# A change to a kernel

A Trainium2 kernel in raw Bass. Each change is traced through the code before it is run; then its result is given, and at the end why.

## The inputs

From the reference program:

~~~python
kernel_name = 'mk_cond_seq_d2_seqx_r2_79ede9'
~~~

The reference program's inputs, by name, type and shape:

~~~text
x: float32 [64, 128, 512]
cond_2048: float32 [64, 1024]
mask_BxSx1_fk1: float32 [64, 128, 1]
mask_BxS_ff1: float32 [64, 128]
L0_cond_ln_w: float32 [512]
L0_cond_ln_b: float32 [512]
L0_cond_Wq: float32 [512, 512]
L0_cond_bq: float32 [512]
L0_cond_Wk: float32 [512, 512]
L0_cond_bk: float32 [512]
L0_cond_Wv: float32 [512, 512]
L0_cond_bv: float32 [512]
L0_cond_W_emb: float32 [1024, 1024]
L0_cond_b_emb: float32 [1024]
L0_cond_ln2_w: float32 [512]
L0_cond_ln2_b: float32 [512]
L0_cond_W_out: float32 [512, 512]
L0_cond_b_out: float32 [512]
L1_cond_norm_w: float32 [512]
L1_cond_norm_b: float32 [512]
L1_cond_q_w: float32 [512, 512]
L1_cond_q_b: float32 [512]
L1_cond_k_w: float32 [512, 512]
L1_cond_k_b: float32 [512]
L1_cond_v_w: float32 [512, 512]
L1_cond_v_b: float32 [512]
L1_cond_emb_w: float32 [1024, 1024]
L1_cond_emb_b: float32 [1024]
L1_cond_sb_norm_w: float32 [512]
L1_cond_sb_norm_b: float32 [512]
L1_cond_out_w: float32 [512, 512]
L1_cond_out_b: float32 [512]
~~~

## The kernel

This version passes the check below. Parts that the changes do not touch are left out, as marked.

~~~python
# ... lines 1 to 4 stand in the diff
F32R = mybir.dt.float32r
ALU = mybir.AluOpType
ACT = mybir.ActivationFunctionType
AX_X = mybir.AxisListType.X
P = 128
PAIR = 2
RING = 3
RB = 64
BIG = -1000000.0
EPS = 1e-5
ROW_MASK = 96
ROW_SHIFT = 98
K_SCORE = 98
K_SHIFTED = 99
def seq(per, pair, k):
    return pair * per + k
def f32(ap):
    return ap.bitcast(F32)
def build(nc, T, out):
    x_d, cond_d = T["x"], T["cond_2048"]
    B, S, D = x_d.shape
    TE = cond_d.shape[1]
    NP = B // PAIR
    C = D // P
    H0, H1 = 8, 16
    HC = H1 // C
    D0, D1 = D // H0, D // H1
# ... lines 32 to 36 left out
    with root:
        def sem(name):
            return root.enter_context(nc.semaphore(name))
        def sb(ctx, name, shape, dt=F32):
            return ctx.enter_context(nc.sbuf_tensor(name, shape, dt))
        ps = [root.enter_context(nc.psum_tensor(f"bank{i}", [P, 512], F32)) for i in range(8)]
        w_hi = sb(root, "w_hi", [P, 4, C, D], F32R)
        w_lo = sb(root, "w_lo", [P, 4, C, D], F32R)
        ident = sb(root, "ident", [P, P])
        ones = sb(root, "ones", [RB, P], F32R)
        bias_rows = sb(root, "bias_rows", [RB, 3, D], F32R)
# ... lines 48 to 67 left out
        setup_common(nc, T, sem, sb, ps, ident, ones, half_gain, half_shift, vec, vec_rows, n_vec, vcol,
                     mask_col, mask_hi, mask_lo, mask_d, eps, neg_half, B, D, C, KE)
        with ExitStack() as ctx:
            key_bias = sb(ctx, "key_bias", [P, D], F32R)
            mask_rows = sb(ctx, "mask_rows", [P, B * P], F32R)
            setup_weights(nc, 0, [("L0_cond_Wq", "L0_cond_bq"), ("L0_cond_Wk", "L0_cond_bk"),
                                  ("L0_cond_Wv", "L0_cond_bv"), ("L0_cond_W_out", "L0_cond_b_out")],
                          "L0_cond_ln_w", "L0_cond_ln_b", T, sem, sb, ps, w_hi, w_lo, bias_rows, vec, vec_rows,
                          vcol, D, C, key_bias=key_bias)
            layer0(nc, ctx, sem, sb, ps, x_d, x1_d, w_hi, w_lo, ident, ones, bias_rows, key_bias, mask_rows,
                   half_gain, half_shift, mask_col, mask_hi, mask_lo, eps, neg_half, B, NP, D, C, H0, D0)
        with ExitStack() as ctx:
            qk_bias = sb(ctx, "qk_bias", [P, 2, C])
            setup_weights(nc, 1, [("L1_cond_q_w", "L1_cond_q_b"), ("L1_cond_k_w", "L1_cond_k_b"),
                                  ("L1_cond_v_w", "L1_cond_v_b"), ("L1_cond_out_w", "L1_cond_out_b")],
                          "L1_cond_norm_w", "L1_cond_norm_b", T, sem, sb, ps, w_hi, w_lo, bias_rows, vec, vec_rows,
                          vcol, D, C, qk_bias=qk_bias)
            layer1(nc, ctx, sem, sb, ps, x1_d, out, w_hi, w_lo, ident, ones, bias_rows, qk_bias,
                   half_gain, half_shift, mask_col, mask_d, eps, neg_half, B, NP, D, C, HC, H1, D1)
def setup_common(nc, T, sem, sb, ps, ident, ones, half_gain, half_shift, vec, vec_rows, n_vec, vcol,
                 mask_col, mask_hi, mask_lo, mask_d, eps, neg_half, B, D, C, KE):
    with ExitStack() as ctx:
# ... lines 90 to 118 left out
        def _(sp):
# ... lines 120 to 128 left out
        def _(pool):
# ... lines 130 to 135 left out
            nc.gpsimd.memset(f32(ones[:]), 1.0).then_inc(consts_ready, 1)
        @block.scalar
        def _(act):
            act.wait_ge(small_in, 16 * len(loads))
            nc.scalar.activation(cond_tanh[:], cond[:], ACT.Tanh, scale=0.5).then_inc(tanh_ready, 1)
# ... lines 141 to 148 left out
        def _(dve):
            dve.wait_ge(small_in, 16 * len(loads))
            nc.vector.tensor_scalar(cond_half[:], cond[:], 0.5, None, ALU.mult).then_inc(cond_step, 1)
            nc.vector.tensor_scalar(mask_term[:], mask_in[:], -1.0, 1.0, ALU.mult, ALU.add).then_inc(mask_step, 1)
            dve.wait_ge(mask_step, 1)
            nc.vector.tensor_scalar(mask_term[:], mask_term[:], BIG, None, ALU.mult).then_inc(mask_step, 1)
# ... lines 155 to 167 left out
            nc.vector.scalar_tensor_tensor(cond_silu[:], cond_tanh[:], 1.0, cond_half[:], ALU.add,
                                           ALU.mult).then_inc(cond_step, 1)
            dve.wait_ge(vec_ready, 1)
            for n, pre in enumerate((("L0_cond_b_emb", "L0_cond_ln2_w", "L0_cond_ln2_b"),
# ... lines 172 to 174 left out
                for c in range(C):
                    nc.vector.tensor_scalar(one_scale[:, n, c, :], ps[4 + n][:, c * B:(c + 1) * B], vcol(be, c),
                                            1.0, ALU.add, ALU.add)
                    last = nc.vector.tensor_scalar(shift[:, n, c, :], ps[4 + n][:, (C + c) * B:(C + c + 1) * B],
                                                   vcol(be, C + c), None, ALU.add)
                last.then_inc(emb_step, 1)
                dve.wait_ge(emb_step, 3 * n + 1)
                for c in range(C):
                    nc.vector.tensor_scalar(half_gain[:, n, c, :], one_scale[:, n, c, :], vcol(gw, c), 0.5,
                                            ALU.mult, ALU.mult)
                    last = nc.vector.scalar_tensor_tensor(shift[:, n, c, :], one_scale[:, n, c, :], vcol(gb, c),
                                                          shift[:, n, c, :], ALU.mult, ALU.add)
                last.then_inc(emb_step, 1)
                dve.wait_ge(emb_step, 3 * n + 2)
                nc.vector.tensor_scalar(half_shift[:, n], shift[:, n], 0.5, None, ALU.mult).then_inc(emb_step, 1)
        @block.tensor
        def _(pe):
# ... lines 192 to 210 left out
def setup_weights(nc, layer, mats, lnw, lnb, T, sem, sb, ps, w_hi, w_lo, bias_rows, vec, vec_rows, vcol, D, C,
                  key_bias=None, qk_bias=None):
    with ExitStack() as ctx:
        raw = [sb(ctx, f"raw{layer}_{n}", [P, C, D]) for n in range(4)]
        bias_in = sb(ctx, f"bias_in{layer}", [1, 4, D])
        bias_f = sb(ctx, f"bias_f{layer}", [1, 4, D])
        raw_in = [sem(f"raw_in{layer}_{n}") for n in range(4)]
# ... lines 218 to 226 left out
        def _(sp):
# ... lines 228 to 232 left out
        def _(pool):
            nc.gpsimd.memset(f32(bias_rows[:]), 0.0).then_inc(cleared, 1)
# ... lines 235 to 240 left out
        def _(pe):
# ... lines 242 to 254 left out
        def _(act):
            for n in range(4):
                act.wait_ge(folded, n + 1)
                nc.scalar.activation(w_hi[:, n], raw[n][:], ACT.Copy).then_inc(split, 1)
        @block.vector
        def _(dve):
            dve.wait_ge(bias_loaded, 64)
            dve.wait_ge(cleared, 3 if key_bias is not None else 1)
            done = 0
            for n in range(4):
                dve.wait_ge(raw_in[n], 16)
                if qk_bias is not None and n < 2:
                    dve.wait_ge(bias_ps, n + 1)
                    r = vec_rows[mats[n][1]][0]
                    nc.vector.tensor_tensor(qk_bias[:, n, :], ps[n][:, 0:C], vec[:, r:r + C], ALU.add)
                else:
                    if n < 3:
                        dve.wait_ge(bias_ps, n + 1)
                        nc.vector.tensor_tensor(bias_f[:, n, :], ps[n][0:1, :], bias_in[:, n, :],
                                                ALU.add).then_inc(bias_step, 1)
                    else:
                        nc.vector.tensor_copy(bias_f[:, n, :], bias_in[:, n, :]).then_inc(bias_step, 1)
                    hi, lo = ((key_bias[0:1, :], key_bias[32:33, :]) if n == 1 else
                              (bias_rows[0:1, rows_of[n], :], bias_rows[32:33, rows_of[n], :]))
                    done += 1
                    dve.wait_ge(bias_step, done)
                    nc.vector.tensor_copy(hi, bias_f[:, n, :]).then_inc(bias_step, 1)
                    done += 1
                    dve.wait_ge(bias_step, done)
                    nc.vector.tensor_tensor(lo, bias_f[:, n, :], f32(hi), ALU.subtract)
                for c in range(C):
                    if n < 3:
                        last = nc.vector.tensor_scalar(raw[n][:, c, :], raw[n][:, c, :], vcol(lnw, c), None, ALU.mult)
                if n < 3:
                    last.then_inc(folded, 1)
                else:
                    nc.vector.tensor_copy(raw[n][:], raw[n][:]).then_inc(folded, 1)
                dve.wait_ge(split, n + 1)
                nc.vector.tensor_tensor(w_lo[:, n], raw[n][:], f32(w_hi[:, n]), ALU.subtract)
def project_rows(nc, w_hi, w_lo, m, a_hi, a_lo, b, bank, C, ones, bias):
    yield nc.tensor.matmul(bank[:, :], ones[:], bias, start=True, stop=False)
    for c in range(C):
        yield nc.tensor.matmul(bank[:, :], a_hi[:, c, b, :], w_hi[:, m, c, :], start=False, stop=False)
        yield nc.tensor.matmul(bank[:, :], a_lo[:, c, b, :], w_hi[:, m, c, :], start=False, stop=False)
        yield nc.tensor.matmul(bank[:, :], a_hi[:, c, b, :], w_lo[:, m, c, :], start=False, stop=(c == C - 1))
def project_features(nc, w_hi, w_lo, m, f, a_hi, a_lo, dst, C, first):
    fs = slice(f * P, (f + 1) * P)
    for c in range(C):
        nc.tensor.matmul(dst, w_hi[:, m, c, fs], a_hi[:, c], start=(first and c == 0), stop=False)
        nc.tensor.matmul(dst, w_hi[:, m, c, fs], a_lo[:, c], start=False, stop=False)
        last = nc.tensor.matmul(dst, w_lo[:, m, c, fs], a_hi[:, c], start=False, stop=(c == C - 1))
    return last
def run(steps):
    last = None
# ... lines 309 to 314 stand in the diff
        body(i, False, True, False)
    body(NP - 2, False, False, False)
    body(NP - 1, False, False, True)
def layer0(nc, ctx, sem, sb, ps, x_d, x1_d, w_hi, w_lo, ident, ones, bias_rows, key_bias, mask_rows,
           half_gain, half_shift, mask_col, mask_hi, mask_lo, eps, neg_half, B, NP, D, C, H, DH):
    Q, K, V, O = range(4)
    BQ, BV, BO = range(3)
    HB = 2
    DV = P + 1
    DY = P + HB
    xr = sb(ctx, "xr", [P, RING, PAIR, D])
    xn = sb(ctx, "xn", [P, PAIR, D])
    xT_hi = sb(ctx, "xT_hi", [P, C, PAIR, P], F32R)
    xT_lo = sb(ctx, "xT_lo", [P, C, PAIR, P], F32R)
    k_neg = sb(ctx, "k_neg", [P, C, PAIR])
    k_exp = sb(ctx, "k_exp", [P, C, PAIR, P])
    q_max = sb(ctx, "q_max", [P, PAIR, H])
    q_exp = sb(ctx, "q_exp", [P, PAIR, D])
    qT = sb(ctx, "qT", [P, PAIR, C, P])
    k_rows = sb(ctx, "k_rows", [P, PAIR, C, P])
    v = sb(ctx, "v", [P, PAIR, C, DV])
    k_sum = sb(ctx, "k_sum", [P, PAIR, C])
    q_sum = sb(ctx, "q_sum", [P, PAIR, H])
    att = sb(ctx, "att", [P, PAIR, C, DY])
    z = sb(ctx, "z", [P, PAIR, D])
    g = sb(ctx, "g", [P, PAIR, C, P])
# ... lines 341 to 353 left out
    gains = sb(ctx, "gains", [P, 2, C, PAIR])
    mask_now = sb(ctx, "mask_now", [P, PAIR])
    seen = sb(ctx, "seen", [P, 1])
    s = {n: sem("l0_" + n) for n in (
        "preset", "rows_preset", "rows_in", "masks", "x_in", "stats", "var", "var_eps", "rstd", "xn", "xT_ps", "xT_hi", "xT_lo",
        "kT_ps", "k_neg", "k_exp", "q_ps", "q_max", "q_less", "q_exp", "v_ps", "v", "q_tr", "k_tr", "qT", "k_rows",
        "att_ps", "k_sum", "att", "y_ps", "q_sum", "y", "y_stats", "y_var", "y_var_eps", "y_rstd", "z", "z_ps", "gains",
        "g", "tanh", "silu", "h_hi", "h_lo", "o_ps", "x1", "stored")}
    block = ctx.enter_context(nc.Block())
    @block.sync
    def _(sp):
# ... lines 365 to 368 left out
        def load(pair, slot):
            sp.dma_start(xr[:, slot], x_d[bass.ds(pair * PAIR, PAIR)].rearrange("b t d -> t b d")).then_inc(s["x_in"], 16)
# ... lines 371 to 386 left out
    def _(pool):
        nc.gpsimd.memset(f32(mask_rows[:]), 1.0).then_inc(s["rows_preset"], 1)
        def inverse_root(n, var, e, to, var_eps_sem, rstd_sem, pair):
            nc.gpsimd.tensor_tensor(e[:], var[:, :, 1], eps[:], ALU.add).then_inc(var_eps_sem, 1)
            pool.wait_ge(var_eps_sem, seq(1, pair, 1))
            nc.gpsimd.tensor_tensor(to[:], e[:], neg_half[:], ALU.pow).then_inc(rstd_sem, 1)
        def end(prev):
            pool.wait_ge(s["y_var"], seq(1, prev, 1))
            inverse_root(0, mv_y, ve_y, rstd_y, s["y_var_eps"], s["y_rstd"], prev)
            nc.gpsimd.tensor_copy(gains[:, 0], half_gain[:, 0, :, bass.ds(prev * PAIR, PAIR)])
            nc.gpsimd.tensor_copy(gains[:, 1], half_shift[:, 0, :, bass.ds(prev * PAIR, PAIR)]).then_inc(s["gains"], 1)
        def norm(pair):
            pool.wait_ge(s["var"], seq(1, pair, 1))
            inverse_root(1, mv, ve, rstd, s["var_eps"], s["rstd"], pair)
# ... lines 401 to 417 left out
    def _(dve):
# ... lines 419 to 423 left out
        def row_stats(pair, slot):
            dve.wait_ge(s["x_in"], seq(16, pair, 16) if not isinstance(pair, int) or pair > 0 else 32)
            for b in range(PAIR):
                nc.vector.bn_stats(stats[:, b], xr[:, slot, b]).then_inc(s["stats"], 1)
            dve.wait_ge(s["stats"], seq(PAIR, pair, PAIR))
# ... lines 429 to 432 left out
        def norm(pair, slot):
            dve.wait_ge(s["rstd"], seq(1, pair, 1))
            for b in range(PAIR):
                nc.vector.tensor_scalar(xn[:, b], xr[:, slot, b], mv[:, b, 0:1], rstd[:, b:b + 1], ALU.subtract,
                                        ALU.mult).then_inc(s["xn"], 1)
        def x_low(pair, banks):
            for b in range(PAIR):
                dve.wait_ge(s["xT_hi"], seq(PAIR, pair, b + 1))
                nc.vector.tensor_tensor(xT_lo[:, :, b, :], banks[b][:, :].rearrange("p (c t) -> p c t", c=C),
                                        f32(xT_hi[:, :, b, :]), ALU.subtract).then_inc(s["xT_lo"], 1)
        def end_norm(prev):
            dve.wait_ge(s["y_rstd"], seq(1, prev, 1))
            for b in range(PAIR):
                nc.vector.tensor_scalar(z[:, b], z[:, b], mv_y[:, b, 0:1], rstd_y[:, b:b + 1], ALU.subtract,
                                        ALU.mult).then_inc(s["z"], 1)
        def end_gate(prev):
            dve.wait_ge(s["gains"], seq(1, prev, 1))
            for b in range(PAIR):
                dve.wait_ge(s["z_ps"], seq(PAIR, prev, b + 1))
                for c in range(C):
                    last = nc.vector.tensor_scalar(g[:, b, c, :], ps[6 + b][:, c * P:(c + 1) * P],
                                                   gains[:, 0, c, b:b + 1], gains[:, 1, c, b:b + 1], ALU.mult, ALU.add)
                last.then_inc(s["g"], 1)
            for b in range(PAIR):
                dve.wait_ge(s["tanh"], seq(PAIR, prev, b + 1))
                nc.vector.scalar_tensor_tensor(hs[:, b], th[:, b], 1.0, g[:, b], ALU.add,
                                               ALU.mult).then_inc(s["silu"], 1)
        def end_add(prev, slot):
            if isinstance(prev, int) and prev > 0:
                dve.wait_ge(s["stored"], seq(16 * PAIR, prev - 1, 16 * PAIR))
            for b in range(PAIR):
                dve.wait_ge(s["o_ps"], seq(PAIR, prev, b + 1))
                nc.vector.tensor_tensor(x1[:, b], ps[b][:, :], xr[:, slot, b], ALU.add).then_inc(s["x1"], 1)
# ... lines 466 to 471 left out
        def query_shift(i, b):
            q3 = ps[2 + b][:, :].rearrange("p (h d) -> p h d", h=H)
# ... lines 474 to 476 left out
            nc.vector.tensor_tensor(q_exp[:, b].rearrange("p (h d) -> p h d", h=H), q3,
                                    q_max[:, b].unsqueeze(2).broadcast_to([P, H, DH]),
# ... lines 479 to 484 left out
        def weights_of(i):
            for b in range(PAIR):
                banks = ((0, 1), (6, 7))[b]
                dve.wait_ge(s["att_ps"], seq(PAIR, i, b + 1))
                for j in range(2):
                    a = ps[banks[j]][:, 0:2 * DV].rearrange("p (c d) -> p c d", c=2)
# ... lines 491 to 493 left out
                for j in range(2):
                    a = ps[banks[j]][:, 0:2 * DV].rearrange("p (c d) -> p c d", c=2)
                    for r in range(2):
                        rows, cols = slice(64 * r, 64 * r + 64), slice(64 * r, 64 * r + 64)
                        last = nc.vector.tensor_tensor(
                            att[rows, b, 2 * j:2 * j + 2, cols], a[rows, :, cols],
                            k_sum[rows, b, 2 * j:2 * j + 2].unsqueeze(2).broadcast_to([64, 2, 64]), ALU.mult)
                last.then_inc(s["att"], 1)
        def outputs(i):
            for b in range(PAIR):
                banks = ((4, 5), (2, 3))[b]
                dve.wait_ge(s["y_ps"], seq(PAIR, i, b + 1))
                for j in range(2):
                    a = ps[banks[j]][:, 0:2 * DY].rearrange("p (c d) -> p c d", c=2)
# ... lines 508 to 511 left out
                for j in range(2):
                    a = ps[banks[j]][:, 0:2 * DY].rearrange("p (c d) -> p c d", c=2)
                    for c in range(2):
                        last = nc.vector.tensor_tensor(
# ... lines 516 to 518 left out
                            ALU.mult)
# ... lines 520 to 530 left out
        def body(i, first, more, last):
# ... lines 532 to 538 left out
            if not first:
                end_gate(i - 1)
# ... lines 541 to 548 left out
            outputs(i)
        bodies(dve, NP, body)
        end_norm(NP - 1)
        end_gate(NP - 1)
        end_add(NP - 1, (NP - 1) % RING)
    @block.scalar
    def _(act):
        def x_high(pair, banks):
            for b in range(PAIR):
                act.wait_ge(s["xT_ps"], seq(PAIR, pair, b + 1))
                nc.scalar.activation(xT_hi[:, :, b, :], banks[b][:, :].rearrange("p (c t) -> p c t", c=C),
                                     ACT.Copy).then_inc(s["xT_hi"], 1)
        def key_exps(i):
            for j in range(2):
                act.wait_ge(s["k_neg"], seq(2, i, j + 1))
                for c in (2 * j, 2 * j + 1):
                    for b in range(PAIR):
                        at = (c - 2 * j) * PAIR * P + b * P
                        last = nc.scalar.activation(k_exp[:, c, b, :], ps[j][:, at:at + P], ACT.Exp,
                                                    bias=k_neg[:, c, b:b + 1])
# ... lines 569 to 573 left out
        def tanhs(prev):
            for b in range(PAIR):
                act.wait_ge(s["g"], seq(PAIR, prev, b + 1))
                nc.scalar.activation(th[:, b], g[:, b], ACT.Tanh).then_inc(s["tanh"], 1)
        def h_high(prev):
            for b in range(PAIR):
                act.wait_ge(s["silu"], seq(PAIR, prev, b + 1))
                nc.scalar.activation(h_hi[:, :, b, :], hs[:, b], ACT.Copy).then_inc(s["h_hi"], 1)
        def values(i, b):
            act.wait_ge(s["v_ps"], seq(PAIR, i, b + 1))
            nc.scalar.activation(v[:, b, :, 0:P], ps[4 + b][:, :].rearrange("p (c d) -> p c d", c=C), ACT.Copy,
                                 scale=mask_now[:, b:b + 1]).then_inc(s["v"], 1)
# ... lines 586 to 592 left out
        def body(i, first, more, last):
# ... lines 594 to 600 left out
            values(i, 0)
            if not first:
                h_high(i - 1)
            values(i, 1)
# ... lines 605 to 609 left out
        h_high(NP - 1)
    @block.tensor
    def _(pe):
        pe.wait_ge(s["preset"], 2)
        pe.wait_ge(s["rows_in"], 32)
        def x_transposed(pair):
            for b in range(PAIR):
                pe.wait_ge(s["xn"], seq(PAIR, pair, b + 1))
                for c in range(C):
                    last = nc.tensor.transpose(ps[2 + b][:, c * P:(c + 1) * P], xn[:, b, c * P:(c + 1) * P], ident[:])
                last.then_inc(s["xT_ps"], 1)
        def z_transposed(prev):
            for b in range(PAIR):
# ... lines 623 to 625 left out
                last.then_inc(s["z_ps"], 1)
        def out_rows(prev):
            for b in range(PAIR):
                pe.wait_ge(s["h_lo"], seq(PAIR, prev, b + 1))
                run(project_rows(nc, w_hi, w_lo, O, h_hi, h_lo, b, ps[b], C, ones,
                                 bias_rows[:, BO, :])).then_inc(s["o_ps"], 1)
        x_transposed(0)
        def body(i, first, more, last):
            pe.wait_ge(s["xT_lo"], seq(PAIR, i, PAIR))
            for f in range(C):
# ... lines 636 to 638 left out
                done = project_features(nc, w_hi, w_lo, K, f, xT_hi, xT_lo, dst, C, False)
                if f % 2:
                    done.then_inc(s["kT_ps"], 1)
            if not first:
                pe.wait_ge(s["y"], seq(PAIR, i - 1, PAIR))
            for b in range(PAIR):
                run(project_rows(nc, w_hi, w_lo, Q, xT_hi, xT_lo, b, ps[2 + b], C, ones,
                                 bias_rows[:, BQ, :])).then_inc(s["q_ps"], 1)
            if not first:
                z_transposed(i - 1)
            for b in range(PAIR):
                run(project_rows(nc, w_hi, w_lo, V, xT_hi, xT_lo, b, ps[4 + b], C, ones,
                                 bias_rows[:, BV, :])).then_inc(s["v_ps"], 1)
            pe.wait_ge(s["k_exp"], seq(2, i, 2))
            if not first:
                out_rows(i - 1)
            for b in range(PAIR):
                pe.wait_ge(s["q_exp"], seq(PAIR, i, b + 1))
                pe.wait_ge(s["v"], seq(PAIR, i, b + 1 if b == 0 else PAIR))
                for c in range(C):
                    done = nc.tensor.transpose(ps[(6, 4)[b]][:, c * P:(c + 1) * P], q_exp[:, b, c * P:(c + 1) * P],
                                               ident[:])
                done.then_inc(s["q_tr"], 1)
                for c in range(C):
                    done = nc.tensor.transpose(ps[(7, 5)[b]][:, c * P:(c + 1) * P], k_exp[:, c, b, :], ident[:])
                done.then_inc(s["k_tr"], 1)
            if not last:
                x_transposed(i + 1)
            for b in range(PAIR):
                banks = ((0, 1), (6, 7))[b]
# ... lines 669 to 672 left out
                for c in range(C):
                    done = nc.tensor.matmul(ps[banks[c // 2]][:, (c % 2) * DV:(c % 2 + 1) * DV], k_rows[:, b, c, :],
                                            v[:, b, c, :], start=True, stop=True)
                done.then_inc(s["att_ps"], 1)
            if not last:
                pe.wait_ge(s["xT_lo"], seq(PAIR, i + 1, PAIR))
            for b in range(PAIR):
                banks = ((4, 5), (2, 3))[b]
                pe.wait_ge(s["att"], seq(PAIR, i, b + 1))
                for c in range(C):
                    done = nc.tensor.matmul(ps[banks[c // 2]][:, (c % 2) * DY:(c % 2 + 1) * DY], qT[:, b, c, :],
                                            att[:, b, c, :], start=True, stop=True)
                done.then_inc(s["y_ps"], 1)
        bodies(pe, NP, body)
        z_transposed(NP - 1)
        out_rows(NP - 1)
def layer1(nc, ctx, sem, sb, ps, x1_d, out, w_hi, w_lo, ident, ones, bias_rows, qk_bias,
           half_gain, half_shift, mask_col, mask_d, eps, neg_half, B, NP, D, C, HC, H, DH):
    Q, K, V, O = range(4)
    BV, BO = 1, 2
    DV = DH + 1
    HB = 512 // P
    HY = H // 2
    xr = sb(ctx, "xr1", [P, RING, PAIR, D])
    xn = sb(ctx, "xn1", [P, PAIR, D])
    xT_hi = sb(ctx, "xT_hi1", [P, C, PAIR, P], F32R)
    xT_lo = sb(ctx, "xT_lo1", [P, C, PAIR, P], F32R)
# ... lines 700 to 703 left out
    v = sb(ctx, "v1", [P, PAIR, H, DV])
    top = sb(ctx, "top", [P, PAIR, H])
    top_T = sb(ctx, "top_T", [H, PAIR, P], F32R)
    prob = sb(ctx, "prob", [P, PAIR, H, P])
    p_sum = sb(ctx, "p_sum", [P, PAIR, H])
    z = sb(ctx, "z1", [P, PAIR, D])
    g = sb(ctx, "g1", [P, PAIR, C, P])
    th = sb(ctx, "th1", [P, PAIR, C, P])
    hs = sb(ctx, "hs1", [P, PAIR, C, P])
    h_hi = sb(ctx, "h_hi1", [P, C, PAIR, P], F32R)
    h_lo = sb(ctx, "h_lo1", [P, C, PAIR, P], F32R)
    y_out = sb(ctx, "y_out", [P, PAIR, D])
    stats = sb(ctx, "stats1", [P, PAIR, 6])
    stats_y = sb(ctx, "stats_y1", [P, PAIR, 6])
    mv = sb(ctx, "mv1", [P, PAIR, 2])
    mv_y = sb(ctx, "mv_y1", [P, PAIR, 2])
    ve = sb(ctx, "ve1", [P, PAIR])
    ve_y = sb(ctx, "ve_y1", [P, PAIR])
    rstd = sb(ctx, "rstd1", [P, PAIR])
    rstd_y = sb(ctx, "rstd_y1", [P, PAIR])
    gains = sb(ctx, "gains1", [P, 2, C, PAIR])
    mask_now = sb(ctx, "mask_now1", [P, PAIR])
    seen = sb(ctx, "seen1", [P, 1])
    s = {n: sem("l1_" + n) for n in (
        "preset", "x_in", "stats", "var", "var_eps", "rstd", "xn", "xT_ps", "xT_hi", "xT_lo", "masks",
        "qk_ps", "qk_hi", "qk_lo", "stack", "v_ps", "v", "s_ps", "top", "top_ps", "top_T",
        "shift0", "shift1", "w_ps", "prob", "y_ps", "p_sum", "y", "y_stats", "y_var", "y_var_eps", "y_rstd", "z",
        "z_ps", "gains", "g", "tanh", "silu", "h_hi", "h_lo", "o_ps", "out", "stored")}
    STACK_DMAS = HC * 3 + 1
# ... lines 733 to 739 stand in the diff
    X_BANKS = (7, 6)
    T_BANKS = (7, 6)
    block = ctx.enter_context(nc.Block())
    @block.sync
    def _(sp):
        sp.wait_ge(s["preset"], 2)
        def load(pair, slot):
            sp.dma_start(xr[:, slot], x1_d[bass.ds(pair * PAIR, PAIR)].rearrange("b t d -> t b d")).then_inc(s["x_in"], 16)
        load(0, 0)
        load(1, 1)
        def restack(i, first):
            if not first:
                sp.wait_ge(s["w_ps"], seq(PAIR * C, i - 1, PAIR * C))
            sp.dma_start(f32(stack[ROW_MASK:ROW_MASK + 2, 1]).rearrange("r a c b t -> r (a c) (b t)"),
                         mask_d[:, bass.ds(i * PAIR, PAIR)].rearrange("r b t -> r (b t)").unsqueeze(1)
                         .broadcast_to([2, H, PAIR * P])).then_inc(s["stack"], 16)
            sp.wait_ge(s["qk_lo"], seq(2 * C, i, 2 * C))
            for a in range(HC):
                rows = slice(DH * a, DH * a + DH)
                for r, (q, k) in enumerate(((Q_HI, K_HI), (Q_LO, K_HI), (Q_HI, K_LO))):
                    sp.dma_start(f32(stack[DH * r:DH * r + DH, :, a]),
                                 f32(parts[rows, q:k + 1:k - q])).then_inc(s["stack"], 16)
        def shift(i, b):
            sp.wait_ge(s["top_T"], seq(PAIR, i, b + 1))
            sp.dma_start(f32(stack[ROW_SHIFT:ROW_SHIFT + 1, 0, :, :, b, :]).rearrange("o a c t -> o (a c) t"),
                         f32(top_T[:, b, :])).then_inc(s[f"shift{b}"], 16)
        def store(prev, b):
# ... lines 767 to 785 left out
    def _(pool):
        nc.gpsimd.memset(f32(stack[ROW_MASK:ROW_MASK + 3]), 1.0).then_inc(s["preset"], 1)
        def end_rstd(prev, b):
            pool.wait_ge(s["y_var"], seq(PAIR, prev, b + 1))
            nc.gpsimd.tensor_tensor(ve_y[:, b:b + 1], mv_y[:, b, 1:2], eps[:, 0:1], ALU.add).then_inc(s["y_var_eps"], 1)
# ... lines 791 to 793 left out
        def end_gains(prev):
            nc.gpsimd.tensor_copy(gains[:, 0], half_gain[:, 1, :, bass.ds(prev * PAIR, PAIR)])
            nc.gpsimd.tensor_copy(gains[:, 1], half_shift[:, 1, :, bass.ds(prev * PAIR, PAIR)]).then_inc(s["gains"], 1)
        def norm(pair):
            pool.wait_ge(s["var"], seq(1, pair, 1))
            nc.gpsimd.tensor_tensor(ve[:], mv[:, :, 1], eps[:], ALU.add).then_inc(s["var_eps"], 1)
            pool.wait_ge(s["var_eps"], seq(1, pair, 1))
# ... lines 801 to 821 left out
    def _(dve):
        nc.vector.memset(v[:], 1.0).then_inc(s["preset"], 1)
        nc.vector.memset(seen[:], 0.0).then_inc(s["out"], PAIR)
        def row_stats(pair, slot):
            dve.wait_ge(s["x_in"], seq(16, pair, 16) if not isinstance(pair, int) or pair > 0 else 32)
            for b in range(PAIR):
                nc.vector.bn_stats(stats[:, b], xr[:, slot, b]).then_inc(s["stats"], 1)
            dve.wait_ge(s["stats"], seq(PAIR, pair, PAIR))
            nc.vector.tensor_copy(seen[:], eps[:, 0:1])
            for b in range(PAIR):
                last = nc.vector.bn_aggr(mv[:, b], stats[:, b])
            last.then_inc(s["var"], 1)
        def norm(pair, slot):
            dve.wait_ge(s["rstd"], seq(1, pair, 1))
            for b in range(PAIR):
                nc.vector.tensor_scalar(xn[:, b], xr[:, slot, b], mv[:, b, 0:1], rstd[:, b:b + 1], ALU.subtract,
                                        ALU.mult).then_inc(s["xn"], 1)
        def x_low(pair, b):
            dve.wait_ge(s["xT_hi"], seq(PAIR, pair, b + 1))
            nc.vector.tensor_tensor(xT_lo[:, :, b, :], ps[X_BANKS[b]][:, :].rearrange("p (c t) -> p c t", c=C),
                                    f32(xT_hi[:, :, b, :]), ALU.subtract).then_inc(s["xT_lo"], 1)
        def qk_low(i, n):
            for c in range(C):
                if c % 2 == 0:
                    dve.wait_ge(s["qk_hi"], seq(2 * C, i, (1 - n) * C + c + 2))
                at = (c % 2) * PAIR * P
                nc.vector.scalar_tensor_tensor(
# ... lines 849 to 856 stand in the diff
                                        negate=True).then_inc(s["top"], 1)
        def end_outputs(prev, b):
            banks = Y_BANKS[b]
            dve.wait_ge(s["y_ps"], seq(PAIR, prev, b + 1))
            for j in range(2):
                a = ps[banks[j]][:, 0:HY * DV].rearrange("p (h d) -> p h d", h=HY)
                last = nc.vector.reciprocal(p_sum[:, b, HY * j:HY * j + HY], a[:, :, DH])
            last.then_inc(s["p_sum"], 1)
            dve.wait_ge(s["p_sum"], seq(PAIR, prev, b + 1))
            for j in range(2):
                a = ps[banks[j]][:, 0:HY * DV].rearrange("p (h d) -> p h d", h=HY)
                last = nc.vector.tensor_tensor(
                    z[:, b, HY * DH * j:HY * DH * (j + 1)].rearrange("p (h d) -> p h d", h=HY), a[:, :, 0:DH],
                    p_sum[:, b, HY * j:HY * j + HY].unsqueeze(2).broadcast_to([P, HY, DH]), ALU.mult)
            last.then_inc(s["y"], 1)
            dve.wait_ge(s["y"], seq(PAIR, prev, b + 1))
            nc.vector.bn_stats(stats_y[:, b], z[:, b]).then_inc(s["y_stats"], 1)
            dve.wait_ge(s["y_stats"], seq(PAIR, prev, b + 1))
            nc.vector.tensor_copy(seen[:], eps[:, 0:1])
            nc.vector.bn_aggr(mv_y[:, b], stats_y[:, b]).then_inc(s["y_var"], 1)
        def end_norm(prev, b):
# ... lines 878 to 891 stand in the diff
        def end_add(prev, slot, b):
            if isinstance(prev, int) and prev > 0:
                dve.wait_ge(s["stored"], seq(16 * PAIR, prev - 1, 16 * PAIR))
            dve.wait_ge(s["o_ps"], seq(PAIR, prev, b + 1))
            nc.vector.tensor_tensor(y_out[:, b], ps[O_BANKS[b]][:, :], xr[:, slot, b], ALU.add).then_inc(s["out"], 1)
        row_stats(0, 0)
        norm(0, 0)
        x_low(0, 0)
        x_low(0, 1)
        def body(i, first, more, last):
            qk_low(i, 1)
            if not last:
                row_stats(i + 1, (i + 1) % RING)
            qk_low(i, 0)
            if not last:
                norm(i + 1, (i + 1) % RING)
            if not first:
# ... lines 909 to 933 stand in the diff
            end_add(NP - 1, (NP - 1) % RING, b)
    @block.scalar
    def _(act):
        def x_high(pair, b):
            act.wait_ge(s["xT_ps"], seq(PAIR, pair, b + 1))
            nc.scalar.activation(xT_hi[:, :, b, :], ps[X_BANKS[b]][:, :].rearrange("p (c t) -> p c t", c=C),
                                 ACT.Copy).then_inc(s["xT_hi"], 1)
        def qk_high(i, n, chunks):
            for c in chunks:
                if c % 2 == 0:
                    act.wait_ge(s["qk_ps"], seq(C, i, (1 - n) * 2 + c // 2 + 1))
                at = (c % 2) * PAIR * P
                nc.scalar.activation(parts[:, HI[n], c].rearrange("p b t -> p (b t)"),
                                     ps[QK_BANKS[n][c // 2]][:, at:at + PAIR * P], ACT.Identity,
                                     bias=qk_bias[:, n, c:c + 1]).then_inc(s["qk_hi"], 1)
        def exps(prev, b):
            for j in range(C):
                act.wait_ge(s["w_ps"], seq(PAIR * C, prev, b * C + j + 1))
# ... lines 952 to 961 stand in the diff
        def h_high(prev, b):
            act.wait_ge(s["silu"], seq(PAIR, prev, b + 1))
            nc.scalar.activation(h_hi[:, :, b, :], hs[:, b], ACT.Copy).then_inc(s["h_hi"], 1)
        def shift_out(i, b):
            act.wait_ge(s["top_ps"], seq(PAIR, i, b + 1))
            nc.scalar.activation(top_T[:, b, :], ps[T_BANKS[b]][0:H, 0:P], ACT.Copy).then_inc(s["top_T"], 1)
        act.wait_ge(s["preset"], 2)
        x_high(0, 0)
        x_high(0, 1)
        def body(i, first, more, last):
            nc.scalar.activation(mask_now[:], mask_col[:, 1, bass.ds(i * PAIR, PAIR)], ACT.Copy).then_inc(s["masks"], 1)
            qk_high(i, 1, (0, 1))
            if not first:
                exps(i - 1, 0)
            qk_high(i, 1, (2, 3))
            if not first:
# ... lines 978 to 1007 stand in the diff
        def z_transposed(prev, b):
            pe.wait_ge(s["z"], seq(PAIR, prev, b + 1))
            for c in range(C):
                last = nc.tensor.transpose(ps[Z_BANKS[b]][:, c * P:(c + 1) * P], z[:, b, c * P:(c + 1) * P], ident[:])
            last.then_inc(s["z_ps"], 1)
        def out_rows(prev, b):
            pe.wait_ge(s["h_lo"], seq(PAIR, prev, b + 1))
            run(project_rows(nc, w_hi, w_lo, O, h_hi, h_lo, b, ps[O_BANKS[b]], C, ones,
                             bias_rows[:, BO, :])).then_inc(s["o_ps"], 1)
        def projected(i, n, chunks):
            for f in chunks:
                dst = ps[QK_BANKS[n][f // 2]][:, (f % 2) * PAIR * P:(f % 2 + 1) * PAIR * P]
                done = project_features(nc, w_hi, w_lo, n, f, xT_hi, xT_lo, dst, C, True)
# ... lines 1021 to 1028 stand in the diff
                if b == 0 and j < 2:
                    pe.wait_ge(s["out"], seq(PAIR, prev, j + 1))
                if b == 0 and j == 2:
                    pe.wait_ge(s["top_T"], seq(PAIR, prev, PAIR))
                if b == 1:
                    pe.wait_ge(s["prob"], seq(PAIR * C, prev, j + 1))
                for a in range(HC):
                    last = nc.tensor.matmul(ps[W_BANKS[j]][:, a * P:(a + 1) * P], stack[0:K_SHIFTED, 1, a, j, b, :],
                                            stack[0:K_SHIFTED, 0, a, j, b, :], start=True, stop=True)
                last.then_inc(s["w_ps"], 1)
        def mixed(prev, b):
            pe.wait_ge(s["prob"], seq(PAIR * C, prev, C + 2 * (b + 1)))
            for h in range(H):
# ... lines 1042 to 1054 stand in the diff
                    last = nc.tensor.matmul(ps[S_BANKS[j]][:, a * P:(a + 1) * P], stack[0:K_SCORE, 0, a, j, b, :],
                                            stack[0:K_SCORE, 1, a, j, b, :], start=True, stop=True)
                last.then_inc(s["s_ps"], 1)
        def shift_row(i, b, last):
            pe.wait_ge(s["top"], seq(PAIR * C, i, C * (b + 1)))
# ... lines 1060 to 1067 stand in the diff
            if not first:
                weight_scores(i - 1, 0)
            projected(i, 1, (2, 3))
# ... lines 1071 to 1105 stand in the diff
            out_rows(NP - 1, b)
_INS = ["x", "cond_2048", "mask_BxSx1_fk1", "mask_BxS_ff1", "L0_cond_ln_w", "L0_cond_ln_b", "L0_cond_Wq",
        "L0_cond_bq", "L0_cond_Wk", "L0_cond_bk", "L0_cond_Wv", "L0_cond_bv", "L0_cond_W_emb", "L0_cond_b_emb",
        "L0_cond_ln2_w", "L0_cond_ln2_b", "L0_cond_W_out", "L0_cond_b_out", "L1_cond_norm_w", "L1_cond_norm_b",
        "L1_cond_q_w", "L1_cond_q_b", "L1_cond_k_w", "L1_cond_k_b", "L1_cond_v_w", "L1_cond_v_b",
        "L1_cond_emb_w", "L1_cond_emb_b", "L1_cond_sb_norm_w", "L1_cond_sb_norm_b", "L1_cond_out_w",
        "L1_cond_out_b"]
def kernel(**inputs):
    import numpy as _np
    import concourse.bacc as _bacc
    from concourse import mybir as _mybir
    from concourse.bass_utils import run_bass_kernel_spmd as _run
    nc = _bacc.Bacc("TRN2", target_bir_lowering=False, num_devices=1)
    arrays, tensors = {}, {}
    for name in _INS:
        a = _np.ascontiguousarray(inputs[name])
        arrays[f"in_{name}"] = a
        tensors[name] = nc.dram_tensor(f"in_{name}", a.shape, _mybir.dt.from_np(a.dtype), kind="ExternalInput").ap()
    out = nc.dram_tensor("out", inputs["x"].shape, _mybir.dt.float32, kind="ExternalOutput").ap()
    build(nc, tensors, out)
    r = _run(nc, [arrays], core_ids=[0])
    return r.results[0]["out"]
~~~

## The check

Each version is built for the chip and then run in the instruction-level simulator with its race detector on. The run must end, and the outputs must be finite and agree with the reference within bounds. A version can fail by a data race, a semaphore race, a deadlock, NaN or inf, wrong values, a read of memory that it has not written, or a refusal by the build. The simulator fills memory that was never written with NaN and refuses most reads of bytes that still belong to an earlier tile.

## Change 1, to the kernel above

~~~diff
--- before.py
+++ after.py
@@ -1,4 +1,5 @@
 from contextlib import ExitStack
+from itertools import islice, zip_longest
 import concourse.bass as bass
 from concourse import mybir
 F32 = mybir.dt.float32
@@ -309,6 +310,9 @@
     for last in steps:
         pass
     return last
+def woven(one, other, n=None):
+    for _ in islice(zip_longest(one, other), n):
+        pass
 def bodies(eng, NP, body):
     body(0, True, True, False)
     with eng.Fori(1, NP - 2) as i:
@@ -733,7 +737,7 @@
     QK_BANKS = ((2, 3), (0, 1))
     W_BANKS = (4, 5, 6, 7)
     Y_BANKS = ((4, 5), (6, 7))
-    V_BANKS = (0, 6)
+    V_BANKS = (0, 1)
     S_BANKS = (2, 3, 0, 1)
     Z_BANKS = (4, 5)
     O_BANKS = (4, 5)
@@ -849,8 +853,8 @@
                     parts[:, LO[n], c].rearrange("p b t -> p (b t)"), ps[QK_BANKS[n][c // 2]][:, at:at + PAIR * P],
                     qk_bias[:, n, c:c + 1], f32(parts[:, HI[n], c]).rearrange("p b t -> p (b t)"), ALU.add,
                     ALU.subtract).then_inc(s["qk_lo"], 1)
-        def maxima(i, b):
-            for j in range(C):
+        def maxima(i, b, banks):
+            for j in banks:
                 dve.wait_ge(s["s_ps"], seq(PAIR * C, i, b * C + j + 1))
                 nc.vector.tensor_reduce(top[:, b, :].rearrange("p (a c) -> p a c", c=C)[:, :, j],
                                         ps[S_BANKS[j]][:, :].rearrange("p (h t) -> p h t", h=HB), AX_X, ALU.max,
@@ -878,14 +882,6 @@
             dve.wait_ge(s["y_rstd"], seq(PAIR, prev, b + 1))
             nc.vector.tensor_scalar(z[:, b], z[:, b], mv_y[:, b, 0:1], rstd_y[:, b:b + 1], ALU.subtract,
                                     ALU.mult).then_inc(s["z"], 1)
-        def end_gate(prev, b):
-            if b == 0:
-                dve.wait_ge(s["gains"], seq(1, prev, 1))
-            dve.wait_ge(s["z_ps"], seq(PAIR, prev, b + 1))
-            for c in range(C):
-                last = nc.vector.tensor_scalar(g[:, b, c, :], ps[Z_BANKS[b]][:, c * P:(c + 1) * P],
-                                               gains[:, 0, c, b:b + 1], gains[:, 1, c, b:b + 1], ALU.mult, ALU.add)
-            last.then_inc(s["g"], 1)
         def end_silu(prev, b):
             dve.wait_ge(s["tanh"], seq(PAIR, prev, b + 1))
             nc.vector.scalar_tensor_tensor(hs[:, b], th[:, b], 1.0, g[:, b], ALU.add, ALU.mult).then_inc(s["silu"], 1)
@@ -909,25 +905,23 @@
                 for b in range(PAIR):
                     end_outputs(i - 1, b)
                     end_norm(i - 1, b)
-                end_gate(i - 1, 0)
-                end_gate(i - 1, 1)
                 end_silu(i - 1, 0)
-            maxima(i, 0)
-            if not first:
-                end_silu(i - 1, 1)
-            maxima(i, 1)
+            maxima(i, 0, (0, 1))
             if not last:
                 x_low(i + 1, 0)
                 x_low(i + 1, 1)
             if not first:
+                end_silu(i - 1, 1)
+            maxima(i, 0, (2, 3))
+            if not first:
                 end_add(i - 1, (i - 1) % RING, 0)
+            maxima(i, 1, range(C))
+            if not first:
                 end_add(i - 1, (i - 1) % RING, 1)
         bodies(dve, NP, body)
         for b in range(PAIR):
             end_outputs(NP - 1, b)
             end_norm(NP - 1, b)
-        for b in range(PAIR):
-            end_gate(NP - 1, b)
         for b in range(PAIR):
             end_silu(NP - 1, b)
         for b in range(PAIR):
@@ -952,10 +946,20 @@
                 nc.scalar.activation(prob[:, b, HB * j:HB * j + HB, :],
                                      ps[W_BANKS[j]][:, :].rearrange("p (h t) -> p h t", h=HB),
                                      ACT.Exp).then_inc(s["prob"], 1)
-        def values(i, b):
+        def values(i, b, first):
             act.wait_ge(s["v_ps"], seq(PAIR, i, b + 1))
+            if not first:
+                act.wait_ge(s["y_ps"], seq(PAIR, i - 1, b + 1))
             nc.scalar.activation(v[:, b, :, 0:DH], ps[V_BANKS[b]][:, :].rearrange("p (h d) -> p h d", h=H), ACT.Copy,
                                  scale=mask_now[:, b:b + 1]).then_inc(s["v"], 1)
+        def gate(prev, b):
+            if b == 0:
+                act.wait_ge(s["gains"], seq(1, prev, 1))
+            act.wait_ge(s["z_ps"], seq(PAIR, prev, b + 1))
+            for c in range(C):
+                last = nc.scalar.activation(g[:, b, c, :], ps[Z_BANKS[b]][:, c * P:(c + 1) * P], ACT.Identity,
+                                            scale=gains[:, 0, c, b:b + 1], bias=gains[:, 1, c, b:b + 1])
+            last.then_inc(s["g"], 1)
         def tanh(prev, b):
             act.wait_ge(s["g"], seq(PAIR, prev, b + 1))
             nc.scalar.activation(th[:, b], g[:, b], ACT.Tanh).then_inc(s["tanh"], 1)
@@ -978,30 +982,37 @@
                 exps(i - 1, 1)
             qk_high(i, 0, range(C))
             act.wait_ge(s["masks"], seq(1, i, 1))
-            values(i, 0)
-            if not first:
+            values(i, 0, first)
+            if not first:
+                gate(i - 1, 0)
                 tanh(i - 1, 0)
-                tanh(i - 1, 1)
+            values(i, 1, first)
+            if not first:
                 h_high(i - 1, 0)
-                h_high(i - 1, 1)
-            values(i, 1)
             if not last:
                 x_high(i + 1, 0)
                 x_high(i + 1, 1)
+            if not first:
+                gate(i - 1, 1)
+                tanh(i - 1, 1)
+                h_high(i - 1, 1)
             shift_out(i, 0)
             shift_out(i, 1)
         bodies(act, NP, body)
         exps(NP - 1, 0)
         exps(NP - 1, 1)
         for b in range(PAIR):
+            gate(NP - 1, b)
             tanh(NP - 1, b)
         for b in range(PAIR):
             h_high(NP - 1, b)
     @block.tensor
     def _(pe):
         pe.wait_ge(s["preset"], 2)
-        def x_transposed(pair, b):
+        def x_transposed(pair, b, first):
             pe.wait_ge(s["xn"], seq(PAIR, pair, b + 1))
+            if not first:
+                pe.wait_ge(s["y"], seq(PAIR, pair - 2, PAIR))
             for c in range(C):
                 last = nc.tensor.transpose(ps[X_BANKS[b]][:, c * P:(c + 1) * P], xn[:, b, c * P:(c + 1) * P], ident[:])
             last.then_inc(s["xT_ps"], 1)
@@ -1021,8 +1032,12 @@
                 if f % 2:
                     done.then_inc(s["qk_ps"], 1)
         def value_rows(i, b):
-            run(project_rows(nc, w_hi, w_lo, V, xT_hi, xT_lo, b, ps[V_BANKS[b]], C, ones,
-                             bias_rows[:, BV, :])).then_inc(s["v_ps"], 1)
+            pe.wait_ge(s["qk_lo"], seq(2 * C, i, 2 * (b + 1)))
+            done = None
+            for done in project_rows(nc, w_hi, w_lo, V, xT_hi, xT_lo, b, ps[V_BANKS[b]], C, ones,
+                                     bias_rows[:, BV, :]):
+                yield
+            done.then_inc(s["v_ps"], 1)
         def weight_scores(prev, b):
             pe.wait_ge(s[f"shift{b}"], seq(16, prev, 16))
             for j in range(C):
@@ -1042,13 +1057,14 @@
                 j, a = h // HY, h % HY
                 last = nc.tensor.matmul(ps[Y_BANKS[b][j]][:, a * DV:(a + 1) * DV], prob[:, b, h, :], v[:, b, h, :],
                                         start=True, stop=True)
+                yield
             last.then_inc(s["y_ps"], 1)
         def scores(i, b):
             if b == 0:
                 pe.wait_ge(s["stack"], seq(16 * STACK_DMAS, i, 16 * STACK_DMAS))
             for j in range(C):
-                if b == 0 and j == 2:
-                    pe.wait_ge(s["v"], seq(PAIR, i, 1))
+                if b == 0 and j >= 2:
+                    pe.wait_ge(s["v"], seq(PAIR, i, j - 1))
                 if b == 1:
                     pe.wait_ge(s["top"], seq(PAIR * C, i, j + 1))
                 for a in range(HC):
@@ -1060,8 +1076,8 @@
             if not last:
                 pe.wait_ge(s["xT_lo"], seq(PAIR, i + 1, b + 1))
             nc.tensor.transpose(ps[T_BANKS[b]][0:H, 0:P], top[:, b, :], ident[:]).then_inc(s["top_ps"], 1)
-        x_transposed(0, 0)
-        x_transposed(0, 1)
+        x_transposed(0, 0, True)
+        x_transposed(0, 1, True)
         def body(i, first, more, last):
             pe.wait_ge(s["xT_lo"], seq(PAIR, i, PAIR))
             projected(i, 1, (0, 1))
@@ -1071,35 +1087,30 @@
             if not first:
                 weight_scores(i - 1, 1)
             projected(i, 0, range(C))
-            if not first:
-                mixed(i - 1, 0)
-            pe.wait_ge(s["qk_lo"], seq(2 * C, i, 2))
-            value_rows(i, 0)
-            if not first:
-                mixed(i - 1, 1)
+            outputs = [() if first else mixed(i - 1, b) for b in range(PAIR)]
+            woven(outputs[0], value_rows(i, 0))
+            values1 = value_rows(i, 1)
+            woven(outputs[1], values1, H // 2)
+            if not first:
                 z_transposed(i - 1, 0)
+            woven(outputs[1], values1)
+            scores(i, 0)
+            if not last:
+                x_transposed(i + 1, 0, first)
+                x_transposed(i + 1, 1, first)
+            if not first:
                 z_transposed(i - 1, 1)
-            scores(i, 0)
-            value_rows(i, 1)
-            if not last:
-                x_transposed(i + 1, 0)
+                out_rows(i - 1, 0)
             scores(i, 1)
-            if not last:
-                pe.wait_ge(s["v"], seq(PAIR, i, PAIR))
-                x_transposed(i + 1, 1)
-            if not first:
-                out_rows(i - 1, 0)
             shift_row(i, 0, last)
             if not first:
                 out_rows(i - 1, 1)
-            if last:
-                pe.wait_ge(s["v"], seq(PAIR, i, PAIR))
             shift_row(i, 1, last)
         bodies(pe, NP, body)
         for b in range(PAIR):
             weight_scores(NP - 1, b)
         for b in range(PAIR):
-            mixed(NP - 1, b)
+            run(mixed(NP - 1, b))
         for b in range(PAIR):
             z_transposed(NP - 1, b)
         for b in range(PAIR):
~~~

### Trace

1. The diff, hunk by hunk.
- Imports `islice, zip_longest`; adds `woven(one, other, n)`, which drives two generators alternately.
- `V_BANKS` moves from (0, 6) to (0, 1).
- `maxima` takes a list of banks (`s_ps`, `top`, banks 2, 3, 0, 1).
- DVE `end_gate` is removed; its waits on `gains` and `z_ps` and its increment of `g` go with it.
- The DVE body is reordered: `maxima(i, 0)` is split, with `x_low` and `end_silu(1)` inside it, and `end_add(0)` goes before `maxima(i, 1)`.
- `values` gains a wait on `y_ps` of i-1; a new ACT `gate` reads Z banks 4/5 and writes `g`.
- ACT body and tail are reordered.
- `x_transposed` gains a wait on `y` of `pair - 2`.
- `value_rows` and `mixed` become generators; `value_rows` waits `qk_lo` at 2*(b+1).
- `scores(i, 0)` waits `v` at j-1 for j = 2, 3.
- The PE body is reordered, two waits on `v` go, and the tail uses `run(mixed(...))`.

2. Do the generators emit every instruction and increment? C = 4 and H = 16, so `project_rows` yields 1 + 12 = 13 times and `mixed` 16 times. With n = None, `islice` runs until both are exhausted, so the lines after the last `yield`, `last.then_inc(s["y_ps"], 1)` and `done.then_inc(s["v_ps"], 1)`, execute. With n = 8 exactly eight steps of each are pulled; the names `outputs[1]` and `values1` keep the generators alive. The second `woven` emits 8 + 5 more and both increments. For `first`, `outputs` holds empty tuples, and values1 runs 8 then 5. `run(mixed(...))` exhausts its generator. Nothing is dropped.

3. Does interleaving damage an accumulation group? The Trainium skill's PSUM page says a `first_mm` clears bits in its own 2 KiB bank only. Value groups sit in banks 0 and 1; `mixed` writes 4,5 and then 6,7; `z_transposed(i - 1, 0)` in the gap writes bank 4. No other matmul enters bank 1 while values1 is open.

4. Are banks 0 and 1 free for values? K projection (n = 1) used bank 0 for chunks 0,1 and bank 1 for 2,3. DVE runs `qk_low(i, 1)` first, so `qk_lo` at 8i+2 means bank 0 has been read, and 8i+4 means bank 1. Each `qk_low` also waits `qk_hi`, so ACT has finished there. The wait `2 * (b + 1)` gives exactly 2 and 4.

5. Scores reuse banks 0 and 1 at j = 2 and 3: the waits are `v` at 2i+1 and 2i+2, one per values read. Banks 2,3 carried Q; the `stack` count requires SP's wait on all 2C = 8 `qk_lo`. For b = 1, `top` at 4b+j order is preserved, since (0,1) then (2,3) increments in j order. Next iteration's projections follow `shift_row(i, 1)`, which waits all 8 `top`. Closed.

6. Can `v` be overwritten while `mixed(i-1)` reads it? i = 1: `values(1, 0)` waits `y_ps` ≥ 1, after the whole of `mixed(0, 0)`; `values(1, 1)` waits ≥ 2. That added wait closes the hazard created by the weave.

7. Y and Z banks. `mixed(i-1, 0)` waits `prob` at C+2 = 6 within the pair: both uses of W banks 4,5 have been exponentiated; b = 1 waits for 8, freeing 6,7. `z_transposed(i-1, 0)` into bank 4 waits `z` at 1, which DVE gives after its last read of banks 4,5 for b = 0. Bank 5 for b = 1 follows `z` at 2. `out_rows(i-1, b)` into the same bank waits `h_lo`, whose visible chain runs `h_hi`, `silu`, `tanh`, `g`, after `gate` read that bank. The `h_lo` producer is left out, but it must follow `h_hi` to have its operand.

8. X banks 7,6. `x_transposed(i+1)` comes after `mixed(i-1, 1)` wrote 6,7. Its wait is `y` at (i-1)*2+2, both outputs read. At i = 0 it is skipped, and the last users were X of pair 0, covered by the `xT_lo` wait at body start. Could the deleted waits on `v` matter? They guarded bank 6 as a V bank, which it no longer is. In the last body no X is written; `shift_row` waits `top`, and DVE issues `maxima` after both `end_outputs`, whose completion it waited on through `y`. T after X waits `xT_lo`. Weight scores on 6,7 wait `top_T`.

9. The new ACT `gate`: Identity with [P,1] scale and bias is legal on PSUM input by the ScalarE page (pointer operands for both). `gains` comes from Pool, waited at prev+1. `tanh` waits `g` before reading. DVE reads `g` in `end_silu` behind `tanh`. Rewriting g[:, b] for i-1 follows ACT's `h_high(i-2, b)`, which waited `silu`, so the DVE read is over; `th` closes the same way.

10. Does Pool overwrite `gains` while ACT still reads it? `end_gains(i-1)` has no wait of its own and the Pool body is left out. Whether it follows `norm(i+1)` or `end_rstd(i-1)`, the preceding wait is on `var` of i+1 or `y_var` of i-1. DVE's `row_stats(i+1)` follows `qk_low(i, 1)`, which waits `qk_hi` of body i; `y_var` needs `prob` of body i. Both ACT increments come after `gate(i-2, 1)` in body i-1 on an in-order engine. Either printed call placed in body i gives the order; a placement ahead of both calls cannot be examined.

11. `xT_hi`, `xT_lo`, `h_hi`, `hs`, `z`: `x_high(i+1)` waits `xT_ps`, issued after every `value_rows(i)` matmul; the TensorE page states matmuls complete in program order. `end_silu(i-1)` follows `end_add(i-2, 1)`, which waited `o_ps`, covering `hs` and `h_hi`. z is rewritten after `y_ps` of a later PE step than its transposes. All ordered.

12. Deadlock, middle trip. PE: mixed0/values0, half of mixed1, z0, rest. z0 needs DVE's `end_norm(0)`, not `y_ps` 2; the DVE order of those calls is unchanged. ACT: values0 needs `v_ps` 1; gate0 needs z0; values1 needs `v_ps` 2 and `y_ps` 2; PE waits for no `v` before emitting them. Scores0 then gets both `v`. ACT h_high0 needs silu0, which precedes `maxima` in DVE. X transposes follow scores0 with no `top` wait. DVE `x_low` gets `xT_hi`; z1 then feeds gate1, tanh1, silu1, `maxima(0,(2,3))`. PE out_rows0 needs h_lo 0 only; then scores1 has `top` 1 to 4. `end_add(0)` gets o_ps 1; `maxima(1)` gets scores1; shift_row0, out_rows1 and `end_add(1)` follow. The wait on `stored` in `end_add`, where `prev` is an int, concerns i-2. No cycle appears.

13. Tail: ACT `exps`, gate0, tanh0, gate1, tanh1, then `h_high`; PE emits both mixed, both z, then out_rows; DVE emits both outputs and norms, then silus. Each wait has an earlier producer. Counts of `g`, `v`, `z_ps` per pair stay at 2, so no wait threshold shifts.

14. No fault follows from the printed lines. The riskiest new access is the interleaved `mixed(i-1)` read of `v` against ACT's write, closed by `act.wait_ge(s["y_ps"], seq(PAIR, i - 1, b + 1))`; next is the X bank reuse, closed by the `y` wait. The remaining doubt is the unseen Pool order around `gains`. The forecast is a pass.

Verdict before the run: it passes the check (chance of passing: 90 in 100).

### Result

The version passed the check.

## Why change 1 passed

A near version failed with a data race:

~~~text
RaceCondition: Single-core race (core 0)
WRITE(v1) without proper synchronization with prior op READ(v1) which is PE instruction #6210, but this WRITE is only synchronized with PE instructions through #6209.
Prior Instruction I-3547 :  PE Matmult out=[dt.float32@bank5_set+165:[[512, 128], [1, 33]]] in=[dt.float32@v1_set+429:[[1056, 128], [1, 33]], dt.float32@prob_set+1664:[[4096, 128], [1, 128]]] start_tensor_calc=True stop_tensor_calc=True tile_size=(128, 128) tile_position=(0, 0) 
[cut]
~~~

From that version to this one:

~~~diff
--- before.py
+++ after.py
@@ -947,6 +947,8 @@
                                      ps[W_BANKS[j]][:, :].rearrange("p (h t) -> p h t", h=HB),
                                      ACT.Exp).then_inc(s["prob"], 1)
-        def values(i, b):
+        def values(i, b, first):
             act.wait_ge(s["v_ps"], seq(PAIR, i, b + 1))
+            if not first:
+                act.wait_ge(s["y_ps"], seq(PAIR, i - 1, b + 1))
             nc.scalar.activation(v[:, b, :, 0:DH], ps[V_BANKS[b]][:, :].rearrange("p (h d) -> p h d", h=H), ACT.Copy,
                                  scale=mask_now[:, b:b + 1]).then_inc(s["v"], 1)
@@ -981,9 +983,9 @@
             qk_high(i, 0, range(C))
             act.wait_ge(s["masks"], seq(1, i, 1))
-            values(i, 0)
+            values(i, 0, first)
             if not first:
                 gate(i - 1, 0)
                 tanh(i - 1, 0)
-            values(i, 1)
+            values(i, 1, first)
             if not first:
                 h_high(i - 1, 0)
~~~

The weave creates the main risk. Before the change, `mixed(i - 1, 0)` was issued whole before `value_rows(i, 0)`. The wait on `v_ps` therefore covered its reads of `v`, since the TensorE page has matmuls complete in program order. Woven, `project_rows` has 1 + 3*4 = 13 matmuls and `mixed` has 16. The `v_ps` increment sits on the 13th value matmul, after the mix for h = 12. The matmuls for h = 13, 14 and 15 follow it, so `v_ps` says nothing about them.

The near version's message fits exactly. `v1_set+429` is 13*33, `prob_set+1664` is 13*128, and `bank5_set+165` is head 8 + 5 = 13 of pair half 0. PE #6210 is thus the first uncovered mix. Likely #6209, through which the write was synchronized, is the 13th value matmul. The unsynchronized write is `values`, which fills `v[:, b, :, 0:DH]`.

The added `act.wait_ge(s["y_ps"], seq(PAIR, i - 1, b + 1))` waits for the increment on h = 15, so all sixteen reads are finished. The call sites pass `first`, which skips the wait only when no earlier mix exists. By the same count b = 1 leaves three mixes uncovered without the wait; not run.

The deciding rule comes from the code's counts and PE order; the message confirms it.

The trace in hindsight. The forecast was right. Step 6 decided it: it named the overwrite of `v` under the weave and closed it with the `y_ps` wait, at 1 for b = 0 and 2 for b = 1 when i = 1. It did not count that 13 against 16 leaves three mixes uncovered. Step 10 rested on the left-out Pool body, and step 7 inferred the left-out producer of `h_lo`. The pass settles in the simulator the doubt about `gains`; it does not settle the chip.

To carry over. When two instruction streams on one engine are interleaved, count their lengths and find which instructions of the longer stream fall after the shorter one's increment. A consumer that relied on that increment for both streams needs a wait that covers those instructions too, such as one on the other stream's own completion.
